# A change to a kernel

A Trainium2 kernel in raw Bass for eight cores. Each change is traced through the code before it is run; then its result is given, and at the end why.

## The inputs

From the reference program:

~~~python
kernel_name = 'mk_sandwich_d1_jaxref_2048_b9e46c'
def setup_inputs(seed: int = 0):
    np.random.seed(seed)
    _w = jnp.asarray
    def _L0_attn_setup():
        import jax, jax.numpy as jnp
        import numpy as np
        B, N, E, H = (1, 4096, 2048, 16)
        D = E // H
        DEGREE = 4
        LN_EPS = 1e-05
        ROPE_BASE = 10000.0
        def rope_cos_sin(n, d):
            inv_freq = 1.0 / ROPE_BASE ** (jnp.arange(0, d, 2, dtype=jnp.float32) / d)
            t = jnp.arange(n, dtype=jnp.float32)[:, None] * inv_freq[None, :]
            return (jnp.cos(t), jnp.sin(t))
        def apply_rope(x, cos, sin):
            x1, x2 = jnp.split(x, 2, axis=-1)
            c = cos[None, :, None, :]
            s = sin[None, :, None, :]
            return jnp.concatenate([x1 * c - x2 * s, x1 * s + x2 * c], axis=-1)
        def layernorm(x, scale, bias, eps=LN_EPS):
            m = jnp.mean(x, axis=-1, keepdims=True)
            v = jnp.var(x, axis=-1, keepdims=True)
            return (x - m) * jax.lax.rsqrt(v + eps) * scale + bias
        def polynomial_attention(q, k, v, degree, is_causal):
            a = jnp.einsum('bhnd,bhmd->bhnm', q, k) ** degree
            if is_causal:
                a = jnp.tril(a)
            denom = jnp.sum(a, axis=-1, keepdims=True)
            return jnp.einsum('bhnm,bhmd->bhnd', a / denom, v)
        key = jax.random.key(seed)
        k0, k1, k2 = jax.random.split(key, 3)
        x = jax.random.normal(k0, (B, N, E), dtype=jnp.float32)
        w_qkv = jax.random.normal(k1, (E, 3 * E), dtype=jnp.float32) * (1.0 / np.sqrt(E))
        w_out = jax.random.normal(k2, (E, E), dtype=jnp.float32) * (1.0 / np.sqrt(E))
        ln_scale = jnp.ones((D,), dtype=jnp.float32)
        ln_bias = jnp.zeros((D,), dtype=jnp.float32)
        return {'x': x, 'w_qkv': w_qkv, 'w_out': w_out, 'ln_scale': ln_scale, 'ln_bias': ln_bias}
    _L0_attn_in = _L0_attn_setup()
    def _L0_ffn_setup():
        import jax, jax.numpy as jnp
        import numpy as np
        def binarize_weight(w):
            alpha = jnp.mean(jnp.abs(w), axis=tuple(range(1, w.ndim)), keepdims=True)
            bw = jnp.where(w >= 0, 1.0, -1.0) * alpha
            return jax.lax.stop_gradient(bw - w) + w
        key = jax.random.key(seed)
        k1, k2, k3 = jax.random.split(key, 3)
        in_features, out_features = (2048, 2048)
        x = jax.random.normal(k1, (8, 2048, in_features), dtype=jnp.float32)
        std = np.sqrt(2.0 / out_features).astype(np.float32)
        weight = jax.random.normal(k2, (out_features, in_features), dtype=jnp.float32) * std
        bias = jax.random.normal(k3, (out_features,), dtype=jnp.float32) * 0.01
        return {'x': x, 'weight': weight, 'bias': bias}
    _L0_ffn_in = _L0_ffn_setup()
    _d = {
        "L0_attn_x": _L0_attn_in["x"],
        "L0_attn_w_qkv": _L0_attn_in["w_qkv"],
        "L0_attn_w_out": _L0_attn_in["w_out"],
        "L0_attn_ln_scale": _L0_attn_in["ln_scale"],
        "L0_attn_ln_bias": _L0_attn_in["ln_bias"],
        "L0_ffn_weight": _L0_ffn_in["weight"],
        "L0_ffn_bias": _L0_ffn_in["bias"],
    }
    _x0 = _d["L0_attn_x"]
    _d["L0_attn_x"] = jax.random.normal(jax.random.fold_in(jax.random.key(seed), 1), (8, 2048, 2048), dtype=_x0.dtype)
    del _x0
    return _d
~~~

## The kernel

This version passes the check below. Parts that the changes do not touch are left out, as marked.

~~~python
import contextlib
import numpy as np
import ml_dtypes
import concourse.bass as bass
import concourse.mybir as mybir
from concourse.ap import AP
from concourse.bass_utils import run_bass_kernel_spmd
F32 = mybir.dt.float32
BF16 = mybir.dt.bfloat16
FP8 = mybir.dt.float8e4
AOT = mybir.AluOpType
ACTF = mybir.ActivationFunctionType
AX = mybir.AxisListType
N = 2048
E = 2048
H = 16
D = 128
MC = 16
KC = 16
NB = 4
EPS = 1e-5
LAG = 4
BLAG = 2
def by_partition(table):
    n = table.shape[1]
    return np.ascontiguousarray(
        table.reshape(16, 128, n).transpose(1, 0, 2).reshape(128, 16 * n))
def by_head(w):
    parts = w.reshape(KC, 128, 3, H, D).transpose(3, 1, 0, 2, 4)
    return np.ascontiguousarray(parts.reshape(H, 128, KC * 384))
def host_consts():
    inv = 1.0 / (10000.0 ** (np.arange(0, D, 2, dtype=np.float32) / D))
    t = np.arange(N, dtype=np.float32)[:, None] * inv[None, :]
    cos = np.cos(t).astype(np.float32)
    sin = np.sin(t).astype(np.float32)
    return {
        "ctab": by_partition(np.concatenate([cos, cos], 1)).astype(ml_dtypes.bfloat16),
        "stab": by_partition(np.concatenate([-sin, sin], 1)).astype(ml_dtypes.bfloat16),
        "ident": np.eye(128, dtype=np.float32).astype(ml_dtypes.bfloat16),
        "tri": np.triu(np.ones((128, 128), np.float32)).astype(ml_dtypes.bfloat16),
    }
class Seen:
    def __init__(self, eng):
        self.eng = eng
        self.top = {}
    def wait_ge(self, sem, value):
        if value > self.top.get(sem.name, 0):
            self.eng.wait_ge(sem, value)
            self.top[sem.name] = value
def unit(h, i, j):
    return h * 40 + 2 * i * (i + 1) + j
def width(i, j):
    return 512 - 128 * max(0, j - 4 * i)
def squared_by_vector(h, u):
    return u % 4 != 0 if h == H - 1 else h == H - 2 and u % 2 == 1
def attention_steps(h):
    order = [(i, j) for i in range(NB) for j in range(4 * i + 4)]
    slot, place = [], 0
    for k, (i, j) in enumerate(order):
        place = max(place + (3 if j == 0 and i > 0 else 0), k + LAG)
        slot.append(place)
        place += 0 if j % 2 == 0 else 1
    done = 0
    for k in range(max(slot) + 1):
        if k < len(order):
            i, j = order[k]
            yield 0.35 + 0.65 * width(i, j) / 512, ("s", h, i, j)
        while done < len(order) and slot[done] <= k:
            i, j = order[done]
            yield 0.0, ("pv", h, i, j)
            if j == 4 * i + 1 or j == 4 * i + 3:
                yield 0.0, ("epi", h, i, (j - 4 * i) // 2)
                if j == 4 * i + 3 and (h == H - 1 or i == NB - 1):
                    yield 0.0, ("spill", h, i, 0)
            done += 1
def steps():
    for p in range(1, H + 2):
        ua = list(attention_steps(p - 2)) if p >= 2 else []
        total = sum(weight for weight, _ in ua)
        done, ia, normed = 0.0, 0, 0
        if 1 <= p <= H:
            yield ("stats", p - 1, 0, 0)
        for m in range(MC):
            if 1 <= p <= H:
                while normed < min(MC, (m + 1) * (16 / 13 if p < H else 4)):
                    yield ("norm", p - 1, normed, 0)
                    normed += 1
                if m == (12 if p < H else 3):
                    yield ("final", p - 1, 0, 0)
                if m == (15 if p < H else 8):
                    yield ("gain", p - 1, 0, 0)
            for q in range(4):
                if p < H:
                    yield ("qkv", p, m, q)
                while ia < len(ua) and done <= total * (4 * m + q + 1) / 64:
                    done += ua[ia][0]
                    yield ua[ia][1]
                    ia += 1
            if m == 1 and 1 <= p and p + 1 < H:
                yield ("wload", p + 1, 0, 0)
            if m == 2 and p == 1:
                yield ("fwload", 0, 0, 0)
            if m == 8 and 1 <= p <= H:
                yield ("fwsign", p - 1, 0, 0)
            if m == 4 and 1 <= p < H:
                yield ("fwload", p, 0, 0)
            if p == H - 1 and 1 <= m <= 11:
                yield ("wout", m - 1, 0, 0)
            if p == H + 1 and m in (4, 9):
                yield ("alpha", m // 5, 0, 0)
            if m == 14 and 1 <= p <= H:
                yield ("fwstore", p - 1, 0, 0)
        while ia < len(ua):
            yield ua[ia][1]
            ia += 1
        if p == H - 1:
            for m in range(11, MC):
                yield ("wout", m, 0, 0)
def build_nc():
    nc = bass.Bass("TRN2", target_bir_lowering=False)
    xh = nc.dram_tensor("xb", [N, E], F32, kind="ExternalInput")
    wqkv = nc.dram_tensor("wqkv", [H, 128, KC * 384], F32, kind="ExternalInput")
    wout = nc.dram_tensor("wout", [E, E], F32, kind="ExternalInput")
    gam = nc.dram_tensor("gam", [D], F32, kind="ExternalInput")
    bet = nc.dram_tensor("bet", [D], F32, kind="ExternalInput")
    fwt = nc.dram_tensor("fwt", [E, E], F32, kind="ExternalInput")
    fb = nc.dram_tensor("fb", [E], F32, kind="ExternalInput")
    ctabh = nc.dram_tensor("ctab", [128, MC * D], BF16, kind="ExternalInput")
    stabh = nc.dram_tensor("stab", [128, MC * D], BF16, kind="ExternalInput")
    identh = nc.dram_tensor("ident", [128, 128], BF16, kind="ExternalInput")
    trih = nc.dram_tensor("tri", [128, 128], BF16, kind="ExternalInput")
    out_h = nc.dram_tensor("out", [N, E], F32, kind="ExternalOutput")
    attn_h = nc.dram_tensor("attn_sc", [MC, 128, H, 128], BF16, kind="Internal")
    sgn_h = nc.dram_tensor("sgn_sc", [E, E], FP8, kind="Internal")
    with contextlib.ExitStack() as top:
        TE = top.enter_context
        def sem(name):
            return TE(nc.semaphore(name))
        LNXT = TE(nc.sbuf_tensor("LNXT", [128, KC * N], BF16))
        GAM = TE(nc.sbuf_tensor("GAM", [128, 1], F32))
        BET = TE(nc.sbuf_tensor("BET", [128, 1], F32))
        CP = TE(nc.sbuf_tensor("CP", [128, 8], F32))
        ACC = TE(nc.sbuf_tensor("ACC", [128, E], F32))
        ONE = TE(nc.sbuf_tensor("ONE", [128, 128], F32))
        CS = TE(nc.sbuf_tensor("CS", [128, 2 * MC * 128], BF16))
        CT, ST = CS[:, 0:MC * 128], CS[:, MC * 128:2 * MC * 128]
        ALPHB = CS.bitcast(F32)
        WH0 = TE(nc.sbuf_tensor("WH0", [128, KC * 384], BF16))
        AT = [WH0[:, i * N:(i + 1) * N] for i in range(3)]
        QR = TE(nc.sbuf_tensor("QR", [128, MC * 256], F32))
        BST = TE(nc.sbuf_tensor("BST", [128, 24], F32))
        OST = TE(nc.sbuf_tensor("OST", [128, 24], F32))
        BM = [TE(nc.sbuf_tensor(f"BM{i}", [128, 8], F32)) for i in range(5)]
        OM = [TE(nc.sbuf_tensor(f"OM{i}", [128, 8], F32)) for i in range(2)]
        CM = [TE(nc.sbuf_tensor(f"CM{i}", [128, 8], F32)) for i in range(2)]
        P0 = TE(nc.psum_tensor("P0", [128, 2048], F32))
        P1 = TE(nc.psum_tensor("P1", [128, 2048], F32))
        PB, PC = P0, P1
        PS = [P0[:, i * 512:(i + 1) * 512] for i in range(4)]
        PQ = [P1[:, i * 512:(i + 1) * 512] for i in range(2)]
        PV = P1[:, 1024:2048]
        C_ZERO, C_I128, C_I2048, C_EPS, C_TWO, C_ONE = 0, 1, 2, 3, 4, 5
        def cp(col):
            return CP[:, col:col + 1]
        with contextlib.ExitStack() as sA:
            TA = sA.enter_context
            TRI = TA(nc.sbuf_tensor("TRI", [128, 128], BF16))
            RINV = [TA(nc.sbuf_tensor(f"RINV{i}", [128, 16], F32)) for i in range(2)]
            IDENT = TA(nc.sbuf_tensor("IDENT", [128, 128], BF16))
            OUTH = TA(nc.sbuf_tensor("OUTH", [128, 2 * N], BF16))
            AFM = TA(nc.sbuf_tensor("AFM", [128, 2 * N], BF16))
            XB = [TA(nc.sbuf_tensor(f"XB{i}", [128, E], F32)) for i in range(2)]
            LNC = TA(nc.sbuf_tensor("LNC", [128, 2 * E], BF16))
            XST = TA(nc.sbuf_tensor("XST", [128, 24], F32))
            XM = [TA(nc.sbuf_tensor(f"XM{i}", [128, 8], F32)) for i in range(2)]
            WH = [WH0, TA(nc.sbuf_tensor("WH1", [128, KC * 384], BF16))]
            T1 = [TA(nc.sbuf_tensor(f"T1{i}", [128, 256], F32)) for i in range(2)]
            T2 = [TA(nc.sbuf_tensor(f"T2{i}", [128, 256], F32)) for i in range(2)]
            QST = TA(nc.sbuf_tensor("QST", [128, 192], F32))
            MEANS = TA(nc.sbuf_tensor("MEANS", [128, 32], F32))
            RQ = TA(nc.sbuf_tensor("RQ", [128, 32], F32))
            SMA = TA(nc.sbuf_tensor("SMA", [128, 32], F32))
            SMB = TA(nc.sbuf_tensor("SMB", [128, 32], F32))
            SMC = TA(nc.sbuf_tensor("SMC", [128, 32], F32))
            QN = TA(nc.sbuf_tensor("QN", [128, MC * 256], BF16))
            QFM = [TA(nc.sbuf_tensor(f"QFM{i}", [128, N], BF16)) for i in range(2)]
            KFM = [TA(nc.sbuf_tensor(f"KFM{i}", [128, N], BF16)) for i in range(2)]
            VPAD = [TA(nc.sbuf_tensor(f"VPAD{i}", [128, MC * 129], BF16))
                    for i in range(2)]
            S4B = [TA(nc.sbuf_tensor(f"S4B{i}", [128, 512], BF16)) for i in range(5)]
            S4B += [LNC[:, 2064 + i * 512:2064 + (i + 1) * 512] for i in range(3)]
            def vpad(h, off, n):
                if h % 3 < 2:
                    return VPAD[h % 3][:, off:off + n]
                return LNC[:, off:off + n]
            XIN = [XB[0][:], XB[1][:], QN.bitcast(F32)[:], OUTH.bitcast(F32)[:],
# ... lines 197 to 203 left out
        with contextlib.ExitStack() as sB:
            TB = sB.enter_context
            SW = TB(nc.sbuf_tensor("SW", [128, KC * E], FP8))
            X = [QR[:, 0:E], QR[:, E:2 * E]]
            X += [TB(nc.sbuf_tensor(f"X{i}", [128, E], F32)) for i in range(2, 5)]
            Y = TB(nc.sbuf_tensor("Y", [128, E], F32))
            JUNK = TB(nc.sbuf_tensor("JUNK", [128, E], BF16))
            LN2C = [TB(nc.sbuf_tensor(f"LN2C{i}", [128, E], BF16)) for i in range(2)]
            L2F = [TB(nc.sbuf_tensor(f"L2F{i}", [128, E], BF16)) for i in range(3)]
# ... lines 213 to 219 left out
        d_l2 = [sem(f"d_l2{i}") for i in range(3)]
        d_out = [sem(f"d_out{i}") for i in range(5)]
        d_ct, d_st, d_tri = sem("d_ct"), sem("d_st"), sem("d_tri")
        d_id = sem("d_id")
        d_x = [sem(f"d_x{i}") for i in range(5)]
        d_w = [sem(f"d_w{i}") for i in range(2)]
        d_qk = [sem(f"d_qk{k}") for k in range(2)]
        d_at = [sem(f"d_at{i}") for i in range(2)]
        d_as = [sem(f"d_as{i}") for i in range(2)]
        d_fw = [sem(f"d_fw{i}") for i in range(2)]
        d_fs = [sem(f"d_fs{i}") for i in range(2)]
        consts, ones = sem("consts"), sem("ones")
        xst, xag, xsd, xrc, xnm = sem("xst"), sem("xag"), sem("xsd"), sem("xrc"), sem("xnm")
        lnc, xtr, xev = sem("lnc"), sem("xtr"), sem("xev")
        pq, t1s, t2s, vp, qr = sem("pq"), sem("t1s"), sem("t2s"), sem("vp"), sem("qr")
        qst, hst, hsd, qn, qf = sem("qst"), sem("hst"), sem("hsd"), sem("qn"), sem("qf")
        ps, s2, s4, tri, pvd = sem("ps"), sem("s2"), sem("s4"), sem("tri"), sem("pvd")
        s4v, rin, oh = sem("s4v"), sem("rin"), sem("oh")
# ... lines 238 to 254 left out
        def rows_landed(c):
            return (d_ae[c], 16) if c < 3 else (d_ar[c % 3], 16 * (c // 3))
        def x_landed(c):
            if c < 2:
                return d_xe[c], 16
            return d_xr[c % 5], 16 * (c // 5 + (0 if c % 5 < 2 else 1))
        def stage_a_over(w):
            w.wait_ge(pvd, 640)
            w.wait_ge(oh, 256)
            w.wait_ge(d_qk[1], 256)
            w.wait_ge(ala, 16)
            w.wait_ge(d_as[0], 128)
            w.wait_ge(d_as[1], 176)
            w.wait_ge(d_fs[0], 128)
            w.wait_ge(d_fs[1], 128)
        def row_steps():
            for c in range(MC + BLAG):
                if c < MC:
                    yield ("proj", c)
                if c >= BLAG:
                    yield ("ffn", c - BLAG)
        def tensor_program(t):
            w = Seen(t)
            def project(h, m, b):
                par, n = h % 2, h * 16 + m
                if b == 0:
                    w.wait_ge(xev, 2 * (m + 1))
                    w.wait_ge(d_w[par], 16 * (h // 2 + 1))
                    w.wait_ge(vp, n - 1)
                for kc in range(4 * b, 4 * b + 4):
# ... lines 285 to 292 left out
            for k in range(MC + 2):
# ... lines 294 to 297 left out
                if 0 <= m < MC:
                    w.wait_ge(lnc, m + 1)
                    for half in range(2):
                        w.wait_ge(xev, 2 * (m - 1) + half + 1)
                        for kc in range(8 * half, 8 * half + 8):
                            mm = t.matmul(P0[:, kc * 128:(kc + 1) * 128],
# ... lines 304 to 307 left out
            for kind, h, a, b in steps():
                if kind == "qkv":
                    project(h, a, b)
                elif kind == "s":
                    i, j = a, b
                    par, u = h % 2, unit(h, i, j)
                    s0 = 512 - width(i, j)
                    w.wait_ge(qf, 2 * (h + 1))
                    w.wait_ge(s2, u - 3)
                    t.matmul(PS[u % 4][:, 0:512 - s0],
                             KFM[par][:, j * 128:(j + 1) * 128],
                             QFM[par][:, i * 512 + s0:(i + 1) * 512],
                             start=True, stop=True).then_inc(ps, 1)
                elif kind == "pv":
                    i, j = a, b
                    u = unit(h, i, j)
# ... lines 324 to 377 left out
        def wc_plane(kc):
            return XB0B[:, 0:E] if kc % 2 == 0 else XB1B[:, E:2 * E]
        def bits_plane(kc):
            return XB0U[:, 0:E] if kc % 2 == 0 else XB1U[:, E:2 * E]
        def sg_plane(kc):
            return XB0E[:, 2 * E + (kc % 2) * E:2 * E + (kc % 2 + 1) * E]
        def vector_program(v):
# ... lines 385 to 395 left out
            def rope(h, m):
                n, b = h * 16 + m, m % 2
                w.wait_ge(pq, n + 1)
                v.tensor_tensor(T1[b][:], PQ[b][:, 0:256],
                                AP(CS, m * 128, [[2 * MC * 128, 128], [0, 2], [1, 128]]),
                                AOT.mult).then_inc(t1s, 1)
                v.tensor_tensor(T2[b][:],
                                AP(P1, b * 512 + 64, [[2048, 128], [128, 2], [-64, 2], [1, 64]]),
                                AP(CS, (MC + m) * 128,
                                   [[2 * MC * 128, 128], [0, 2], [1, 128]]),
                                AOT.mult).then_inc(t2s, 1)
                w.wait_ge(t1s, n + 1)
                w.wait_ge(t2s, n + 1)
                v.tensor_tensor(QR[:, m * 256:(m + 1) * 256], T1[b][:], T2[b][:],
                                AOT.add).then_inc(qr, 1)
                w.wait_ge(qr, n + 1)
                w.wait_ge(hst, 7 * h)
                for k in range(2):
                    col = 2 * m + k
                    o = m * 256 + k * 128
                    v.bn_stats(QST[:, col * 6:col * 6 + 6],
                               QR[:, o:o + 128]).then_inc(qst, 1)
            for k in range(MC + 3):
                if k < MC:
# ... lines 420 to 424 left out
                if 1 <= k <= MC:
                    xm = XM[(k - 1) % 2]
                    w.wait_ge(xsd, k)
                    v.reciprocal(xm[:, 3:4], xm[:, 2:3]).then_inc(xrc, 1)
                    w.wait_ge(xrc, k)
                    v.tensor_scalar(xm[:, 4:5], xm[:, 0:1], xm[:, 3:4], -1.0, AOT.mult,
                                    AOT.mult).then_inc(xnm, 1)
                if k < MC:
                    w.wait_ge(xst, 4 * (k + 1))
# ... lines 434 to 441 left out
            w.wait_ge(xtr, 32)
            v.memset(AP(LNC, 128, [[2 * E, 128], [129, 16], [1, 1]]), 1.0).then_inc(ones, 1)
            w.wait_ge(lnc, 16)
            w.wait_ge(d_gam, 16)
            w.wait_ge(d_bet, 16)
            for kind, h, a, bb in steps():
                par = h % 2
                if kind == "qkv" and bb == 3:
                    rope(h, a)
                elif kind == "stats":
                    w.wait_ge(qst, 32 * (h + 1))
                    me, ve, mo, vo = (AP(QST, k, [[192, 128], [6, 32]]) for k in (1, 2, 4, 5))
                    v.tensor_tensor(SMA[:], me, mo, AOT.add).then_inc(hst, 1)
                    v.tensor_tensor(SMB[:], me, mo, AOT.subtract).then_inc(hst, 1)
                    v.tensor_tensor(SMC[:], ve, vo, AOT.add).then_inc(hst, 1)
                    w.wait_ge(hst, 7 * h + 2)
                    v.tensor_tensor(SMB[:], SMB[:], SMB[:], AOT.mult).then_inc(hst, 1)
                    v.tensor_scalar(MEANS[:], SMA[:], 0.5, None, AOT.mult,
                                    AOT.bypass).then_inc(hst, 1)
                    w.wait_ge(hst, 7 * h + 4)
                    v.scalar_tensor_tensor(SMC[:], SMB[:], 32.0, SMC[:], AOT.mult,
                                           AOT.add).then_inc(hst, 1)
                    w.wait_ge(hsd, h + 1)
                    v.reciprocal(RQ[:], SMB[:]).then_inc(hst, 1)
                elif kind == "norm":
                    m = a
                    w.wait_ge(hst, 7 * h + 7)
                    for k in range(2):
                        col = 2 * m + k
                        o = m * 256 + k * 128
                        w.wait_ge(d_qk[k], 16 * h)
                        v.tensor_scalar(
                            QN[:, k * N + m * 128:k * N + m * 128 + 128],
                            QR[:, o:o + 128], MEANS[:, col:col + 1], RQ[:, col:col + 1],
                            AOT.subtract, AOT.mult).then_inc(qn, 1)
                elif kind == "gain":
                    for k, fm in ((0, QFM), (1, KFM)):
                        w.wait_ge(d_qk[k], 16 * (h + 1))
                        v.tensor_scalar(fm[par][:], fm[par][:], GAM[:], BET[:], AOT.mult,
                                        AOT.add).then_inc(qf, 1)
                elif kind == "s" and squared_by_vector(h, unit(h, a, bb)):
                    u, nj = unit(h, a, bb), width(a, bb)
                    w.wait_ge(s2, u + 1)
                    w.wait_ge(pvd, u - 7)
                    v.tensor_tensor(S4B[u % 8][:, 0:nj], S2B[u % 4][:, 0:nj],
                                    S2B[u % 4][:, 0:nj], AOT.mult).then_inc(s4v, 1)
                elif kind == "epi":
                    i, half = a, bb
                    blk = i * 4 + 2 * half
                    w.wait_ge(pvd, unit(h, i, 4 * i + 2 * half + 1) + 1)
                    v.reciprocal(RINV[par][:, blk:blk + 2],
                                 AP(P1, 1024 + half * 512 + 128, [[2048, 128], [256, 2]])
                                 ).then_inc(rin, 1)
                    w.wait_ge(rin, 8 * h + 2 * i + half + 1)
                    w.wait_ge(d_at[par], 16 * (h // 2))
                    for sub in range(2 * half, 2 * half + 2):
                        o = par * N + (i * 4 + sub) * 128
                        v.tensor_scalar(OUTH[:, o:o + 128],
                                        PV[:, 256 * sub:256 * sub + 128],
                                        RINV[par][:, i * 4 + sub:i * 4 + sub + 1], None,
                                        AOT.mult, AOT.bypass).then_inc(oh, 1)
                elif kind == "fwsign":
                    kc = h
# ... lines 505 to 513 left out
                    w.wait_ge(ala, kc)
                    v.tensor_tensor(ACC[:], wpl, ACC[:], AOT.add).then_inc(ala, 1)
                elif kind == "alpha":
                    w.wait_ge(pal, h + 1)
# ... lines 518 to 521 left out
            for kind, c in row_steps():
                if kind == "proj":
# ... lines 524 to 532 left out
                    w.wait_ge(bsd, c + 1)
                    v.reciprocal(bm[:, 3:4], bm[:, 2:3]).then_inc(brc, 1)
                    w.wait_ge(brc, c + 1)
                    w.wait_ge(*x_landed(c))
                    v.scalar_tensor_tensor(x[:], PB[:], bm[:, 3:4], x[:], AOT.mult,
                                           AOT.add).then_inc(o1, 1)
                    v.tensor_scalar(bm[:, 4:5], bm[:, 0:1], bm[:, 3:4], -1.0, AOT.mult,
                                    AOT.mult).then_inc(bnm, 1)
                    w.wait_ge(o1, c + 1)
                    w.wait_ge(oag, c)
# ... lines 543 to 547 left out
                    w.wait_ge(osd, c + 1)
                    v.reciprocal(om[:, 3:4], om[:, 2:3]).then_inc(orc, 1)
                    w.wait_ge(orc, c + 1)
                    stage_a_over(w)
                    w.wait_ge(d_l2[(c - 2) % 3], 16 * ((c - 2) // 3 + 1))
                    v.tensor_scalar(LN2C[c % 2][:], x[:], om[:, 0:1], om[:, 3:4],
                                    AOT.subtract, AOT.mult).then_inc(l2c, 1)
                else:
                    bm, cm, x = BM[c % 5], CM[c % 2], X[c % 5]
                    w.wait_ge(d_bias, 16)
                    for nb in range(4):
                        w.wait_ge(pc, 4 * c + nb + 1)
                        w.wait_ge(fin, c)
                        v.tensor_tensor(Y[:, nb * 512:(nb + 1) * 512],
                                        PC[:, nb * 512:(nb + 1) * 512],
                                        ALPHB[:, nb * 512:(nb + 1) * 512],
                                        AOT.mult).then_inc(mul, 1)
                    w.wait_ge(mul, 4 * (c + 1))
                    v.scalar_tensor_tensor(Y[:], Y[:], 0.0, ACC[:], AOT.add, AOT.add,
# ... lines 567 to 571 left out
                    v.tensor_tensor(cm[:, 5:6], cm[:, 4:5], cm[:, 4:5],
                                    AOT.mult).then_inc(cst, 1)
                    w.wait_ge(cst, 6 * c + 2)
                    w.wait_ge(ysq, c + 1)
                    v.scalar_tensor_tensor(cm[:, 2:3], cm[:, 1:2], 1.0 / 2048.0, cm[:, 5:6],
                                           AOT.mult, AOT.subtract).then_inc(cst, 1)
                    w.wait_ge(csd, c + 1)
                    v.reciprocal(cm[:, 3:4], cm[:, 6:7]).then_inc(cst, 1)
                    w.wait_ge(cst, 6 * c + 4)
                    v.tensor_scalar(cm[:, 5:6], cm[:, 4:5], cm[:, 3:4], -1.0, AOT.mult,
                                    AOT.mult).then_inc(cst, 1)
                    w.wait_ge(cst, 6 * c + 5)
                    w.wait_ge(bnm, c + 1)
                    v.tensor_tensor(cm[:, 7:8], cm[:, 5:6], bm[:, 4:5],
                                    AOT.add).then_inc(cst, 1)
                    w.wait_ge(xsh, c + 1)
                    v.scalar_tensor_tensor(x[:], Y[:], cm[:, 3:4], x[:], AOT.mult,
                                           AOT.add).then_inc(fin, 1)
        def scalar_program(s):
            w = Seen(s)
            w.wait_ge(consts, 6)
            def values(h, m):
                w.wait_ge(t2s, h * 16 + m + 1)
                w.wait_ge(pvd, 40 * (h - 2))
                s.activation(vpad(h, m * 129, 128), PQ[m % 2][:, 256:384],
                             ACTF.Identity).then_inc(vp, 1)
            for k in range(MC + 3):
                if 2 <= k < MC + 2:
                    for half in range(2):
                        w.wait_ge(xtr, 2 * (k - 2) + half + 1)
                        o = (k - 2) * E + half * 1024
                        s.activation(LNXT[:, o:o + 1024],
                                     P0[:, half * 1024:(half + 1) * 1024],
                                     ACTF.Identity).then_inc(xev, 1)
                if 1 <= k <= MC:
                    m = k - 1
                    w.wait_ge(xnm, m + 1)
                    w.wait_ge(xtr, 2 * (m - 1))
                    s.activation(LNC[:, (m % 2) * E:(m % 2 + 1) * E], XIN[m % 5],
                                 ACTF.Identity, bias=XM[m % 2][:, 4:5],
                                 scale=XM[m % 2][:, 3:4]).then_inc(lnc, 1)
                if k < MC:
                    xm = XM[k % 2]
                    w.wait_ge(xag, k + 1)
                    s.activation(xm[:, 2:3], xm[:, 1:2], ACTF.Sqrt,
                                 bias=cp(C_EPS)).then_inc(xsd, 1)
                if k >= 3:
                    values(0, k - 3)
            for kind, h, a, bb in steps():
                if kind == "qkv" and bb == 3:
                    values(h, a)
                elif kind == "stats":
                    w.wait_ge(hst, 7 * h + 6)
                    s.activation(SMB[:], SMC[:], ACTF.Sqrt, bias=cp(C_EPS),
                                 scale=1.0 / 128.0).then_inc(hsd, 1)
                elif kind == "s":
                    i, j = a, bb
                    u, nj = unit(h, i, j), width(i, j)
                    w.wait_ge(ps, u + 1)
                    if u >= 4:
                        w.wait_ge(*s4_at[u - 4])
                    s.activation(S2B[u % 4][:, 0:nj], PS[u % 4][:, 0:nj],
                                 ACTF.Square).then_inc(s2, 1)
                    if not squared_by_vector(h, u):
                        w.wait_ge(s2, u + 1)
                        w.wait_ge(pvd, u - 7)
                        s.activation(S4B[u % 8][:, 0:nj], S2B[u % 4][:, 0:nj],
                                     ACTF.Square).then_inc(s4, 1)
            for kind, c in row_steps():
                if kind == "proj":
                    bm, om = BM[c % 5], OM[c % 2]
                    w.wait_ge(bag, c + 1)
                    s.activation(bm[:, 2:3], bm[:, 1:2], ACTF.Sqrt,
                                 bias=cp(C_EPS)).then_inc(bsd, 1)
                    w.wait_ge(oag, c + 1)
                    s.activation(om[:, 2:3], om[:, 1:2], ACTF.Sqrt,
                                 bias=cp(C_EPS)).then_inc(osd, 1)
                else:
                    cm, x = CM[c % 2], X[c % 5]
# ... lines 651 to 656 left out
                    s.activation(cm[:, 6:7], cm[:, 2:3], ACTF.Sqrt,
                                 bias=cp(C_EPS)).then_inc(csd, 1)
                    w.wait_ge(cst, 6 * c + 6)
                    s.activation(x[:], x[:], ACTF.Identity,
                                 bias=cm[:, 7:8]).then_inc(xsh, 1)
        def gpsimd_program(g):
            w = Seen(g)
            def wload(h):
                w.wait_ge(pq, 16 * (h - 1))
                g.dma_start(out=WH[h % 2][:], in_=wqkv[h, :, :]).then_inc(d_w[h % 2], 16)
# ... lines 667 to 677 left out
            for kind, h, a, b in steps():
                if kind == "wload":
                    wload(h)
                elif kind == "s" and b - 4 * a >= 0:
# ... lines 682 to 684 left out
                    g.tensor_tensor(S4B[u % 8][:, 0:128], S4B[u % 8][:, 0:128], TRI[:],
                                    AOT.mult).then_inc(tri, 1)
                elif kind == "fwload":
                    kc = h
                    w.wait_ge(lnc, 16)
                    w.wait_ge(ala, kc - 1)
                    g.dma_start(out=wc_plane(kc),
                                in_=fwt[kc * 128:(kc + 1) * 128, :]
                                ).then_inc(d_fw[kc % 2], 16)
                elif kind == "fwstore":
                    kc = h
                    w.wait_ge(sg, kc + 1)
                    g.dma_start(out=sgn_h[kc * 128:(kc + 1) * 128, :],
                                in_=sg_plane(kc)).then_inc(d_fs[kc % 2], 16)
                elif kind == "wout":
                    w.wait_ge(pq, 240 + h + 1)
                    if h >= 11:
                        w.wait_ge(d_qk[1], 240)
                    g.dma_start(out=LNXT[:, h * E:(h + 1) * E],
                                in_=wout[h * 128:(h + 1) * 128, :]).then_inc(d_wo, 16)
            stage_a_over(w)
            g.dma_start(out=X[2][:], in_=xh[256:384, :]).then_inc(d_xr[2], 16)
            g.dma_start(out=AP(SW, 0, [[KC * E, 128], [E, 16], [1, E]]),
                        in_=AP(sgn_h, 0, [[E, 128], [E * 128, 16], [1, E]])
                        ).then_inc(d_sw, 16)
            for c in (3, 4):
                g.dma_start(out=X[c][:], in_=xh[c * 128:(c + 1) * 128, :]
                            ).then_inc(d_xr[c], 16)
            w.wait_ge(pal, 2)
            g.dma_start(out=ACC[:], in_=AP(fb, 0, [[0, 128], [1, E]])).then_inc(d_bias, 16)
            for kind, c in row_steps():
                if kind == "proj":
# ... lines 717 to 730 left out
            for k in range(5):
                w.wait_ge(d_out[k], 16 * len(range(k, MC, 5)))
        def sync_program(y):
            w = Seen(y)
            for c in range(MC):
                w.wait_ge(lnc, c - 4)
                y.dma_start(out=XIN[c % 5], in_=xh[c * 128:(c + 1) * 128, :]
                            ).then_inc(d_x[c % 5], 16)
            for kind, h, a, b in steps():
                par = h % 2
                if kind == "final":
                    w.wait_ge(qn, 32 * (h + 1))
                    w.wait_ge(ps, 40 * (h - 1))
                    for k, fm in ((0, QFM), (1, KFM)):
                        y.dma_start_transpose(
                            AP(fm[par], 0, [[N, 128], [128, 16], [1, 128]]),
                            QN[:, k * N:(k + 1) * N]).then_inc(d_qk[k], 16)
                elif kind == "spill":
                    first, blocks = (4 * a, 4) if h == H - 1 else (0, MC)
                    turn = h // 2 + (a if h == H - 1 else 0)
                    place = par * N + first * 128
                    w.wait_ge(oh, 16 * h + first + blocks)
                    w.wait_ge(d_as[par], 16 * (h // 2))
                    y.dma_start_transpose(
                        AP(AFM, place, [[2 * N, 128], [128, blocks], [1, 128]]),
                        AP(OUTH, place, [[2 * N, 128], [128, blocks], [1, 128]])
                    ).then_inc(d_at[par], 16)
                    w.wait_ge(d_at[par], 16 * (turn + 1))
                    y.dma_start(out=AP(attn_h, first * 128 * H * 128 + h * 128,
                                       [[H * 128, 128], [128 * H * 128, blocks], [1, 128]]),
                                in_=AP(AFM, place, [[2 * N, 128], [128, blocks], [1, 128]])
                                ).then_inc(d_as[par], 16)
                    if h == H - 1 and a == 1:
                        w.wait_ge(qn, 512)
                        for c in range(2):
                            y.dma_start(out=X[c][:], in_=xh[c * 128:(c + 1) * 128, :]
# ... lines 767 to 783 left out
        block = TE(nc.Block())
        @block.tensor
        def _(t):
            tensor_program(t)
        @block.vector
        def _(v):
            vector_program(v)
        @block.scalar
        def _(s):
            scalar_program(s)
        @block.gpsimd
        def _(g):
            gpsimd_program(g)
        @block.sync
        def _(y):
            sync_program(y)
    return nc
_CACHE = {}
# ... lines 802 to 808 left out
    base = {
        "wqkv": by_head(np.asarray(L0_attn_w_qkv, np.float32)),
        "wout": np.ascontiguousarray(np.asarray(L0_attn_w_out, np.float32)),
        "gam": np.ascontiguousarray(np.asarray(L0_attn_ln_scale, np.float32)),
        "bet": np.ascontiguousarray(np.asarray(L0_attn_ln_bias, np.float32)),
        "fwt": np.ascontiguousarray(np.asarray(L0_ffn_weight, np.float32).T),
# ... lines 815 to 823 left out
~~~

## The check

Each version is built for the chip and then run in the instruction-level simulator with its race detector on. The run must end, and the outputs must be finite and agree with the reference within bounds. A version can fail by a data race, a semaphore race, a deadlock, NaN or inf, wrong values, a read of memory that it has not written, or a refusal by the build. The simulator fills memory that was never written with NaN and refuses most reads of bytes that still belong to an earlier tile.

## Change 1, to the kernel above

~~~diff
--- before.py
+++ after.py
@@ -52,7 +52,8 @@
 def width(i, j):
     return 512 - 128 * max(0, j - 4 * i)
 def squared_by_vector(h, u):
-    return u % 4 != 0 if h == H - 1 else h == H - 2 and u % 2 == 1
+    k = u % 40
+    return h == H - 1 and (k % 2 == 1 if k < 12 else k % 4 != 0)
 def attention_steps(h):
     order = [(i, j) for i in range(NB) for j in range(4 * i + 4)]
     slot, place = [], 0
@@ -73,49 +74,78 @@
                 if j == 4 * i + 3 and (h == H - 1 or i == NB - 1):
                     yield 0.0, ("spill", h, i, 0)
             done += 1
+def progress(g):
+    return (g - 25) * 7 / 106 if g < 131 else (g - 19) / 16
+def normal_steps(p, m):
+    late = p - 1
+    if p == 1:
+        plan = {0: [("stats", 0, 0), ("norm", 0, 0, 4)], 1: [("norm", 0, 4, 8)],
+                2: [("final", 0, 0)], 3: [("stats", 0, 1), ("norm", 0, 8, 12)],
+                4: [("norm", 0, 12, 16)], 5: [("final", 0, 1)], 6: [("gain", 0, 0)],
+                8: [("gain", 0, 1)]}
+    elif p < H:
+        plan = {0: [("stats", late, 1)], 1: [("gain", late, 0), ("norm", late, 8, 10)],
+                2: [("norm", late, 10, 12)], 3: [("norm", late, 12, 14)],
+                4: [("norm", late, 14, 16)], 5: [("final", late, 1)], 7: [("gain", late, 1)]}
+    else:
+        plan = {0: [("gain", late, 0), ("stats", late, 1), ("norm", late, 8, 12)],
+                1: [("norm", late, 12, 16), ("final", late, 1)], 7: [("gain", late, 1)]}
+    if p < H:
+        for k, place in enumerate((8, 9, 10, 11, 12, 13, 14)):
+            first, end = min(8, 2 * k - 2), min(8, 2 * k)
+            if k == 0:
+                plan[place] = plan.get(place, []) + [("stats", p, 0)]
+            elif first < end:
+                plan[place] = [("norm", p, first, end)]
+            elif place == 14:
+                plan[place] = [("final", p, 0)]
+    for one in plan.get(m, []):
+        if one[0] == "norm":
+            for block in range(one[2], one[3]):
+                yield ("norm", one[1], block, 0)
+        else:
+            yield one + (0,)
 def steps():
-    for p in range(1, H + 2):
-        ua = list(attention_steps(p - 2)) if p >= 2 else []
-        total = sum(weight for weight, _ in ua)
-        done, ia, normed = 0.0, 0, 0
-        if 1 <= p <= H:
-            yield ("stats", p - 1, 0, 0)
-        for m in range(MC):
-            if 1 <= p <= H:
-                while normed < min(MC, (m + 1) * (16 / 13 if p < H else 4)):
-                    yield ("norm", p - 1, normed, 0)
-                    normed += 1
-                if m == (12 if p < H else 3):
-                    yield ("final", p - 1, 0, 0)
-                if m == (15 if p < H else 8):
-                    yield ("gain", p - 1, 0, 0)
+    stream = []
+    for h in range(H):
+        one = list(attention_steps(h))
+        total = sum(weight for weight, _ in one)
+        stream += [(weight / total, step) for weight, step in one]
+    done, at = 0.0, 0
+    yield ("fwload", 0, 0, 0)
+    yield ("fwload", 1, 0, 0)
+    for p in range(1, H + 1):
+        for m in range(MC if p < H else MC + 4):
+            yield from normal_steps(p, m)
             for q in range(4):
                 if p < H:
                     yield ("qkv", p, m, q)
-                while ia < len(ua) and done <= total * (4 * m + q + 1) / 64:
-                    done += ua[ia][0]
-                    yield ua[ia][1]
-                    ia += 1
-            if m == 1 and 1 <= p and p + 1 < H:
+                while at < len(stream) and done < progress(16 * p + m + (q + 1) / 4) - 1e-6:
+                    done += stream[at][0]
+                    yield stream[at][1]
+                    at += 1
+            if m == 1 and p + 1 < H:
                 yield ("wload", p + 1, 0, 0)
-            if m == 2 and p == 1:
-                yield ("fwload", 0, 0, 0)
-            if m == 8 and 1 <= p <= H:
-                yield ("fwsign", p - 1, 0, 0)
-            if m == 4 and 1 <= p < H:
-                yield ("fwload", p, 0, 0)
+            if m == 6 and p == 1:
+                yield ("fwsign", 0, 0, 0)
+                yield ("fwstore", 0, 0, 0)
+            if p < H:
+                if m == 4 and p + 1 < H:
+                    yield ("fwload", p + 1, 0, 0)
+                if m == 14:
+                    yield ("fwsign", p, 0, 0)
+                if m == 15:
+                    yield ("fwstore", p, 0, 0)
             if p == H - 1 and 1 <= m <= 11:
                 yield ("wout", m - 1, 0, 0)
-            if p == H + 1 and m in (4, 9):
+            if p == H and m == 8:
+                for kc in range(11, KC):
+                    yield ("wout", kc, 0, 0)
+            if p == H and m in (4, 9):
                 yield ("alpha", m // 5, 0, 0)
-            if m == 14 and 1 <= p <= H:
-                yield ("fwstore", p - 1, 0, 0)
-        while ia < len(ua):
-            yield ua[ia][1]
-            ia += 1
-        if p == H - 1:
-            for m in range(11, MC):
-                yield ("wout", m, 0, 0)
+    while at < len(stream):
+        yield stream[at][1]
+        at += 1
 def build_nc():
     nc = bass.Bass("TRN2", target_bir_lowering=False)
     xh = nc.dram_tensor("xb", [N, E], F32, kind="ExternalInput")
@@ -223,7 +253,7 @@
         d_id = sem("d_id")
         d_x = [sem(f"d_x{i}") for i in range(5)]
         d_w = [sem(f"d_w{i}") for i in range(2)]
-        d_qk = [sem(f"d_qk{k}") for k in range(2)]
+        d_qk = [[sem(f"d_qk{k}_{i}") for i in range(2)] for k in range(2)]
         d_at = [sem(f"d_at{i}") for i in range(2)]
         d_as = [sem(f"d_as{i}") for i in range(2)]
         d_fw = [sem(f"d_fw{i}") for i in range(2)]
@@ -261,7 +291,8 @@
         def stage_a_over(w):
             w.wait_ge(pvd, 640)
             w.wait_ge(oh, 256)
-            w.wait_ge(d_qk[1], 256)
+            w.wait_ge(d_qk[1][0], 256)
+            w.wait_ge(d_qk[1][1], 256)
             w.wait_ge(ala, 16)
             w.wait_ge(d_as[0], 128)
             w.wait_ge(d_as[1], 176)
@@ -312,7 +343,7 @@
                     i, j = a, b
                     par, u = h % 2, unit(h, i, j)
                     s0 = 512 - width(i, j)
-                    w.wait_ge(qf, 2 * (h + 1))
+                    w.wait_ge(qf, 4 * h + (2 if i < 2 else 4))
                     w.wait_ge(s2, u - 3)
                     t.matmul(PS[u % 4][:, 0:512 - s0],
                              KFM[par][:, j * 128:(j + 1) * 128],
@@ -409,7 +440,7 @@
                 v.tensor_tensor(QR[:, m * 256:(m + 1) * 256], T1[b][:], T2[b][:],
                                 AOT.add).then_inc(qr, 1)
                 w.wait_ge(qr, n + 1)
-                w.wait_ge(hst, 7 * h)
+                w.wait_ge(hst, 7 * (2 * h - 1 + m // 8))
                 for k in range(2):
                     col = 2 * m + k
                     o = m * 256 + k * 128
@@ -449,35 +480,39 @@
                 if kind == "qkv" and bb == 3:
                     rope(h, a)
                 elif kind == "stats":
-                    w.wait_ge(qst, 32 * (h + 1))
-                    me, ve, mo, vo = (AP(QST, k, [[192, 128], [6, 32]]) for k in (1, 2, 4, 5))
-                    v.tensor_tensor(SMA[:], me, mo, AOT.add).then_inc(hst, 1)
-                    v.tensor_tensor(SMB[:], me, mo, AOT.subtract).then_inc(hst, 1)
-                    v.tensor_tensor(SMC[:], ve, vo, AOT.add).then_inc(hst, 1)
-                    w.wait_ge(hst, 7 * h + 2)
-                    v.tensor_tensor(SMB[:], SMB[:], SMB[:], AOT.mult).then_inc(hst, 1)
-                    v.tensor_scalar(MEANS[:], SMA[:], 0.5, None, AOT.mult,
+                    base, cols = 7 * (2 * h + a), slice(16 * a, 16 * a + 16)
+                    w.wait_ge(qst, 32 * h + 16 * (a + 1))
+                    me, ve, mo, vo = (AP(QST, 96 * a + k, [[192, 128], [6, 16]])
+                                      for k in (1, 2, 4, 5))
+                    v.tensor_tensor(SMA[:, cols], me, mo, AOT.add).then_inc(hst, 1)
+                    v.tensor_tensor(SMB[:, cols], me, mo, AOT.subtract).then_inc(hst, 1)
+                    v.tensor_tensor(SMC[:, cols], ve, vo, AOT.add).then_inc(hst, 1)
+                    w.wait_ge(hst, base + 2)
+                    v.tensor_tensor(SMB[:, cols], SMB[:, cols], SMB[:, cols],
+                                    AOT.mult).then_inc(hst, 1)
+                    v.tensor_scalar(MEANS[:, cols], SMA[:, cols], 0.5, None, AOT.mult,
                                     AOT.bypass).then_inc(hst, 1)
-                    w.wait_ge(hst, 7 * h + 4)
-                    v.scalar_tensor_tensor(SMC[:], SMB[:], 32.0, SMC[:], AOT.mult,
-                                           AOT.add).then_inc(hst, 1)
-                    w.wait_ge(hsd, h + 1)
-                    v.reciprocal(RQ[:], SMB[:]).then_inc(hst, 1)
+                    w.wait_ge(hst, base + 4)
+                    v.scalar_tensor_tensor(SMC[:, cols], SMB[:, cols], 32.0, SMC[:, cols],
+                                           AOT.mult, AOT.add).then_inc(hst, 1)
+                    w.wait_ge(hsd, 2 * h + a + 1)
+                    v.reciprocal(RQ[:, cols], SMB[:, cols]).then_inc(hst, 1)
                 elif kind == "norm":
-                    m = a
-                    w.wait_ge(hst, 7 * h + 7)
+                    m, half = a, a // 8
+                    w.wait_ge(hst, 7 * (2 * h + half + 1))
                     for k in range(2):
                         col = 2 * m + k
                         o = m * 256 + k * 128
-                        w.wait_ge(d_qk[k], 16 * h)
+                        w.wait_ge(d_qk[k][half], 16 * h)
                         v.tensor_scalar(
                             QN[:, k * N + m * 128:k * N + m * 128 + 128],
                             QR[:, o:o + 128], MEANS[:, col:col + 1], RQ[:, col:col + 1],
                             AOT.subtract, AOT.mult).then_inc(qn, 1)
                 elif kind == "gain":
                     for k, fm in ((0, QFM), (1, KFM)):
-                        w.wait_ge(d_qk[k], 16 * (h + 1))
-                        v.tensor_scalar(fm[par][:], fm[par][:], GAM[:], BET[:], AOT.mult,
+                        w.wait_ge(d_qk[k][a], 16 * (h + 1))
+                        part = fm[par][:, a * 1024:(a + 1) * 1024]
+                        v.tensor_scalar(part, part, GAM[:], BET[:], AOT.mult,
                                         AOT.add).then_inc(qf, 1)
                 elif kind == "s" and squared_by_vector(h, unit(h, a, bb)):
                     u, nj = unit(h, a, bb), width(a, bb)
@@ -621,9 +656,9 @@
                 if kind == "qkv" and bb == 3:
                     values(h, a)
                 elif kind == "stats":
-                    w.wait_ge(hst, 7 * h + 6)
-                    s.activation(SMB[:], SMC[:], ACTF.Sqrt, bias=cp(C_EPS),
-                                 scale=1.0 / 128.0).then_inc(hsd, 1)
+                    w.wait_ge(hst, 7 * (2 * h + a) + 6)
+                    s.activation(SMB[:, 16 * a:16 * a + 16], SMC[:, 16 * a:16 * a + 16],
+                                 ACTF.Sqrt, bias=cp(C_EPS), scale=1.0 / 128.0).then_inc(hsd, 1)
                 elif kind == "s":
                     i, j = a, bb
                     u, nj = unit(h, i, j), width(i, j)
@@ -699,7 +734,7 @@
                 elif kind == "wout":
                     w.wait_ge(pq, 240 + h + 1)
                     if h >= 11:
-                        w.wait_ge(d_qk[1], 240)
+                        w.wait_ge(d_qk[1][1], 256)
                     g.dma_start(out=LNXT[:, h * E:(h + 1) * E],
                                 in_=wout[h * 128:(h + 1) * 128, :]).then_inc(d_wo, 16)
             stage_a_over(w)
@@ -739,12 +774,13 @@
             for kind, h, a, b in steps():
                 par = h % 2
                 if kind == "final":
-                    w.wait_ge(qn, 32 * (h + 1))
+                    w.wait_ge(qn, 32 * h + 16 * (a + 1))
                     w.wait_ge(ps, 40 * (h - 1))
                     for k, fm in ((0, QFM), (1, KFM)):
+                        o = k * N + a * 1024
                         y.dma_start_transpose(
-                            AP(fm[par], 0, [[N, 128], [128, 16], [1, 128]]),
-                            QN[:, k * N:(k + 1) * N]).then_inc(d_qk[k], 16)
+                            AP(fm[par], a * 1024, [[N, 128], [128, 8], [1, 128]]),
+                            QN[:, o:o + 1024]).then_inc(d_qk[k][a], 16)
                 elif kind == "spill":
                     first, blocks = (4 * a, 4) if h == H - 1 else (0, MC)
                     turn = h // 2 + (a if h == H - 1 else 0)
~~~

### Trace

1. The hunks, in order.
 - `squared_by_vector`: head 14 goes wholly to ScalarE; head 15 takes odd k below 12, then k%4 != 0.
 - `progress`, `normal_steps`, `steps`: the heads' attention becomes one stream paced by `progress`. Stats, norm, final and gain become half-head steps; fwload, fwsign, fwstore, wout and alpha move.
 - `d_qk`: two semaphores become four, `[k][half]`.
 - `stage_a_over`: waits on both halves of `d_qk[1]`.
 - Scores: the `qf` wait becomes 4h+2 or 4h+4.
 - `rope`: the `hst` wait becomes 7*(2h-1+m//8).
 - Vector stats, norm and gain: column slices of 16, fm slices of 1024.
 - Scalar sqrt: the same slices.
 - wout: waits `d_qk[1][1]` at 256.
 - Sync `final`: `qn` target 32h+16(a+1), half transposes.

2. `normal_steps` by hand. For p=1 the plan has keys 0–6 and 8; key 8 appends `stats(1,0)` after `gain(0,1)`. For k=1..4, (first,end) is (0,2),(2,4),(4,6),(6,8) at m=9..12. For k=5 it is (8,8), so nothing; k=6 gives final(p,0) at m=14. For p=16 only the late half remains. Every head gets both stats, 16 norms, two finals and two gains. Three-field entries gain one zero, so each step has four fields.

3. Is `hst` ordered? Vector order is stats (0,0),(0,1),(1,0),(1,1)..., seven increments each, so (h,a) spans base 7(2h+a). Inside, base+2 covers SMA and SMB, base+4 the squared SMB, base+6 the SMC that ScalarE reads, and `hsd` 2h+a+1 guards the reciprocal. Norm waits 7*(2h+half+1), the end of its own half. Before the next stats, vector has waited `hsd`, so ScalarE's SMC read and SMB write are finished.

4. QST reuse. rope(h,m<8) overwrites columns 0–15 and waits 7(2h-1), the end of stats(h-1,0). For m≥8, 7·2h is the end of stats(h-1,1), issued at pass h, m=0 (pass 1: m=3). The stats side needs `qst` 32h+16(a+1): stats(p,0) stands before qkv 8, after ropes 0–7, which give exactly 16. Offset 96a is 16 columns times 6. For h=0 the rope target is at most 0.

5. Can rope overwrite QR before norm reads it? In pass p, norm(p-1,8..15) is issued at m=1..4 and rope(p,8) at m=8; norm(p,0..7) is issued at m=9..12, before pass p+1. In pass 1, norm 0–3 stands at m=0 and 4–7 at m=1, ahead of ropes 0 and 4. These reads stand before rope's T1 and T2 products on VectorE, and rope waits `t1s` and `t2s` n+1 before it writes QR; VectorE is strict FIFO, so those counts cover the reads too.

6. QN and the transposes. norm(h, half) waits `d_qk[k][half]` ≥ 16h, meaning final(h-1,half) landed. `final` waits `qn`, which runs in order head 0 half 0 (16), head 0 half 1 (32), and so on; final(h,a) thus sees its own eight blocks. A second DMA on one `d_qk` semaphore needs norms that waited for the first, so two are never in flight on it and a partial count cannot mislead. The Trainium skill warns of exactly that sharing, and of transposes from two streams; here all transposes issue from sync.

7. QFM/KFM overwrite. final(h,0) waits `ps` ≥ 40(h-1), so every score of head h-2 has finished. Does that deadlock? Stream position at g=16p+14 must pass p-1: p=2, g=46, 21·7/106=1.39 against 1; p=7, 101·7/106=6.67 against 6; p=8, 123/16=7.69 against 7; p=15, 14.69 against 14. All scores needed are earlier in the common order.

8. Is a score ever listed before its gain? Head h starts when `progress` exceeds h: h=0 at g=25 (p1, m9, gains at m6 and m8); h=1 at 40.1 (p2, m8); h=4 at 85.6 (p5, m5.6); h=7 at 131 (p8, m3); h=15 at 259 (p16, m3). gain(h,0) stands at m=1 or m=0. Rows i≥2 need gain(h,1) at m=7. Rows 0 and 1 weigh 3.025+7.025 of 36.1, or 0.278. For h≥7 that is 4.45 block steps, so row 2 starts near m=7.45, after the gain; for h=6, 3.86+4.2=8.1. The tightest case clears m=7. Rows 0 and 1 touch query columns and key blocks below 1024 only, so `qf` 4h+2 covers their bytes. Gains are issued in head-half order, so the counts match.

9. V slots. values(h) waits `pvd` 40(h-2), heads through h-3. At pass h, progress(16h) is 1.52 for h=3 (need 1), 5.75 for h=7 (need 5), 13.8 for h=15 (need 13). `attention_steps` drains each head before the next, so no pv hides behind a blocked scalar queue.

10. Earlier attention in pass 1 uses S4B[5..7] at LNC column 2064 on. Vector's ones memset ends at column 2063, vector waited `xtr` 32, and scalar's prologue waited it for its last eviction. S2B's definition is left out.

11. Squares. The vector's `pvd` u-7 needs pv u-8. The lag reaches 7 after a row's +3, so pv(u-8) is listed before s(u). Fewer units move to VectorE than before. The `s4_at` table is in left-out lines.

12. FFN weights. fwload 0 and 1 wait `lnc` 16, and `ala` targets -1 and 0; they fill different planes. fwload 2 at pass 1, m=4 blocks GpSimd on `ala` 1, given by fwsign 0 at m=6; no score, hence no mask, is due before m=9. Later fwload(p+1) needs fwsign(p-1), one pass back. Signs number 1+15=16, stores 8 per parity, as `stage_a_over` asks. The fwsign body is partly left out.

13. wout 0–10 at pass 15 wait `pq` 240+h+1, already issued. wout 11–15 at p=16, m=8 wait `d_qk[1][1]` 256 = final(15,1), listed at m=1 after norms 8–15. That final needs `ps` 560, heads through 13, while the stream is past 14.8. GpSimd's stall therefore depends on nothing behind it.

14. Does the earlier alpha hit live data? Its tensor lines are left out, including its PSUM target. fwsign 15 now precedes ropes 14 and 15, so `ala` 16 no longer implies rope(15,15). But before alpha 0 (end of p16, m4) the stream has reached 15.125, so s(15) units 0–5 are listed. Those waited `qf` 62, which follows rope(15,15) on vector, and `s2` 601, which follows values(15,15) on scalar. The PQ readers and the last CS reads are over; alpha's result is written by vector after its ropes.

15. End. At m=19, progress is 257/16=16.06, so the stream empties inside pass 16. spill(15,1) loads QR after `qn` 512. `stage_a_over` reaches 256 on both key halves; query transposes are covered through `qf`, scores and `pvd` 640.

16. No printed line leads to a failure. The riskiest access is row 2's score reading the second K/Q half, closed by `w.wait_ge(qf, 4 * h + (2 if i < 2 else 4))` with the gain listed just before. The remaining doubt lies in the left-out alpha and fwsign lines. The forecast is a pass.

Verdict before the run: it passes the check (chance of passing: 83 in 100).

### Result

The version passed the check. It also gave the right result on a Trainium2 chip.

## Why change 1 passed

A near version failed with a semaphore race:

~~~text
SemaphoreRace: DVE (I-11855) waits for semaphore $137 d_qk0 >= 16, which can be met by SP (I-22105) (incremented it to 16) and also by SP (I-22108) (incremented it to 32): on hardware the wait may pass after either.
~~~

From that version to this one:

~~~diff
--- before.py
+++ after.py
@@ -254,5 +254,5 @@
         d_x = [sem(f"d_x{i}") for i in range(5)]
         d_w = [sem(f"d_w{i}") for i in range(2)]
-        d_qk = [sem(f"d_qk{k}") for k in range(2)]
+        d_qk = [[sem(f"d_qk{k}_{i}") for i in range(2)] for k in range(2)]
         d_at = [sem(f"d_at{i}") for i in range(2)]
         d_as = [sem(f"d_as{i}") for i in range(2)]
@@ -292,5 +292,6 @@
             w.wait_ge(pvd, 640)
             w.wait_ge(oh, 256)
-            w.wait_ge(d_qk[1], 512)
+            w.wait_ge(d_qk[1][0], 256)
+            w.wait_ge(d_qk[1][1], 256)
             w.wait_ge(ala, 16)
             w.wait_ge(d_as[0], 128)
@@ -503,5 +504,5 @@
                         col = 2 * m + k
                         o = m * 256 + k * 128
-                        w.wait_ge(d_qk[k], 16 * (2 * h + half - 1))
+                        w.wait_ge(d_qk[k][half], 16 * h)
                         v.tensor_scalar(
                             QN[:, k * N + m * 128:k * N + m * 128 + 128],
@@ -510,5 +511,5 @@
                 elif kind == "gain":
                     for k, fm in ((0, QFM), (1, KFM)):
-                        w.wait_ge(d_qk[k], 16 * (2 * h + a + 1))
+                        w.wait_ge(d_qk[k][a], 16 * (h + 1))
                         part = fm[par][:, a * 1024:(a + 1) * 1024]
                         v.tensor_scalar(part, part, GAM[:], BET[:], AOT.mult,
@@ -734,5 +735,5 @@
                     w.wait_ge(pq, 240 + h + 1)
                     if h >= 11:
-                        w.wait_ge(d_qk[1], 512)
+                        w.wait_ge(d_qk[1][1], 256)
                     g.dma_start(out=LNXT[:, h * E:(h + 1) * E],
                                 in_=wout[h * 128:(h + 1) * 128, :]).then_inc(d_wo, 16)
@@ -780,5 +781,5 @@
                         y.dma_start_transpose(
                             AP(fm[par], a * 1024, [[N, 128], [128, 8], [1, 128]]),
-                            QN[:, o:o + 1024]).then_inc(d_qk[k], 16)
+                            QN[:, o:o + 1024]).then_inc(d_qk[k][a], 16)
                 elif kind == "spill":
                     first, blocks = (4 * a, 4) if h == H - 1 else (0, MC)
~~~

The place where this could most easily break is the half-head transposes and the counts on them. In pass 1 the plan lists `final` for head 0's second half at block 5, before `gain` for its first half at block 6. `final` waits only on `qn` 32 and a `ps` target below zero, and norms 8–15 are issued before that gain. So both transposes of one operand can be in flight while VectorE waits for the first.

In the near version both raised `d_qk[k]`, and `gain` waited `16 * (2 * h + a + 1)`, which is 16. That is the message: `d_qk0 >= 16`, met by SP at 16 and again at 32. `Seen` emits a 16 target once and the norms of head 0 have targets of at most 0, so the wait is gain(0,0). The rule is stated by the message, and the Trainium skill's DMA page gives the reason: two DMAs sharing a semaphore can fill each other's count.

Here `d_qk[k][half]` holds one half. Its next increment, final(1,0), needs `qn` 48, from norms that first pass `w.wait_ge(d_qk[k][half], 16 * h)`. The near version on a chip: not run.

The trace in hindsight. The forecast was right. Step 6 decided it: "two are never in flight on it" is the property the near version lacked, although step 16 ranked the `qf` wait as riskier.

Step 14 has a false detail: "fwsign 15 now precedes ropes 14 and 15". `fwsign` at m == 14 is listed after that block's `qkv` loop, so rope(15,14) comes first and only rope(15,15) follows. Its conclusion about `ala` 16 still stands.

These counts hold on recount: 21·7/106 = 1.39, 10.05/36.1 = 0.278, 3 + 4.45 = 7.45, 242/16 = 15.125.

Steps 12 and 14 rested partly on left-out fwsign and alpha lines. The result settles those doubts, and that of the left-out `s4_at` and S2B lines, for this run.

To carry over. When a change splits one DMA per round into two, check for each wait whether the second DMA can be issued before that wait passes. The first round's listing may differ from the steady one, and where both can be in flight on one semaphore and a wait counts only the first, one cure is to give each its own semaphore, as here.
